# A change to a kernel

A Trainium2 kernel in raw Bass. Each change is traced through the code before it is run; then its result is given, and at the end why.

## The inputs

From the reference program:

~~~python
kernel_name = 'mk_adj_preln_d2_adj_512_130db9'
_drawn_inputs = setup_inputs
def setup_inputs(seed: int = 0):
    np.random.seed(seed)
    _w = jnp.asarray
    def _rec_inputs():
        import jax
        import jax.numpy as jnp
        _gk = jax.random.key(seed)
        x = 7.22e-05 + 1 * jax.random.normal(jax.random.fold_in(_gk, 1), (64, 256, 512), jnp.float32)
        _a = jax.random.bernoulli(jax.random.fold_in(_gk, 2), 0.125, (64, 256, 256))
        _a = jnp.logical_or(_a, jnp.swapaxes(_a, -1, -2))
        _a = jnp.logical_or(_a, jnp.eye(256, dtype=bool))
        _af = _a.astype(jnp.float32)
        _af = _af * jax.random.uniform(jax.random.fold_in(_gk, 3), (64, 256, 256), jnp.float32, 0.05, 1)
        adj = _af
        return x, adj
    x, adj = _rec_inputs()
    def _L0_gnn_setup():
        import jax, jax.numpy as jnp
        import numpy as np
        B, N, D = (8, 2048, 512)
        key = jax.random.key(seed)
        ks = jax.random.split(key, 8)
        scale = 0.5 / np.sqrt(D)
        x = jax.random.normal(ks[0], (B, N, D), dtype=jnp.float32)
        adj = jax.random.uniform(ks[1], (B, N, N), dtype=jnp.float32)
        Wq_w = jax.random.normal(ks[2], (D, D), dtype=jnp.float32) * scale
        Wk_w = jax.random.normal(ks[3], (D, D), dtype=jnp.float32) * scale
        Wv_w = jax.random.normal(ks[4], (D, D), dtype=jnp.float32) * scale
        Wq_b = jnp.zeros((D,), dtype=jnp.float32)
        Wk_b = jnp.zeros((D,), dtype=jnp.float32)
        Wv_b = jnp.zeros((D,), dtype=jnp.float32)
        return {'x': x, 'adj': adj, 'Wq_w': Wq_w, 'Wq_b': Wq_b, 'Wk_w': Wk_w, 'Wk_b': Wk_b, 'Wv_w': Wv_w, 'Wv_b': Wv_b}
    _L0_gnn_all = _L0_gnn_setup()
    _L0_gnn_in = {k: v for k, v in _L0_gnn_all.items() if k in ('Wq_w', 'Wq_b', 'Wk_w', 'Wk_b', 'Wv_w', 'Wv_b', )}
    del _L0_gnn_all
    def _L1_gnn_setup():
        import jax, jax.numpy as jnp
        import numpy as np
        EPS = 1e-06
        key = jax.random.key(seed)
        k1, k2, k3 = jax.random.split(key, 3)
        B, N, F, O = (8, 4096, 512, 512)
        x = jax.random.normal(k1, (B, N, F), dtype=jnp.float32)
        adj = jax.random.uniform(k2, (B, N, N), dtype=jnp.float32)
        W = jax.random.normal(k3, (O, 2 * F), dtype=jnp.float32) * (1.0 / np.sqrt(2 * F))
        return {'x': x, 'adj': adj, 'W': W}
    _L1_gnn_all = _L1_gnn_setup()
    _L1_gnn_in = {k: v for k, v in _L1_gnn_all.items() if k in ('W', )}
    del _L1_gnn_all
    return {
        "x": x,
        "adj": adj,
        "L0_gnn_Wq_w": _L0_gnn_in["Wq_w"],
        "L0_gnn_Wq_b": _L0_gnn_in["Wq_b"],
        "L0_gnn_Wk_w": _L0_gnn_in["Wk_w"],
        "L0_gnn_Wk_b": _L0_gnn_in["Wk_b"],
        "L0_gnn_Wv_w": _L0_gnn_in["Wv_w"],
        "L0_gnn_Wv_b": _L0_gnn_in["Wv_b"],
        "L1_gnn_W": _L1_gnn_in["W"],
    }
def setup_inputs(seed=0):
    import zlib
    import numpy as np
    out = dict(_drawn_inputs(seed))
    spreads = {'L0_gnn_Wq_b': (0.0, 0.1), 'L0_gnn_Wk_b': (0.0, 0.1), 'L0_gnn_Wv_b': (0.0, 0.1)}
    factors = {}
    for name, (base, spread) in spreads.items():
        noise = np.random.default_rng([zlib.crc32(name.encode()), seed]).standard_normal(out[name].shape)
        drawn = base * np.exp(spread * noise) if base else spread * noise
        out[name] = jnp.asarray(drawn.astype(out[name].dtype))
    for name, factor in factors.items():
        out[name] = (out[name] * factor).astype(out[name].dtype)
    return out
~~~

## The kernel

This version passes the check below. Parts that the changes do not touch are left out, as marked.

~~~python
from contextlib import ExitStack
import concourse.bass as bass
from concourse import mybir
F32 = mybir.dt.float32
F32R = mybir.dt.float32r
I32 = mybir.dt.int32
ALU = mybir.AluOpType
ACT = mybir.ActivationFunctionType
AX_X = mybir.AxisListType.X
P = 128
LN_EPS = 1e-5
DEG_EPS = 1e-6
Q = 32
A11, A12, S1, S3, S2, A22, S4 = range(1, 8)
T3, T1, T2, T4, B22, B21, B11 = range(1, 8)
PRODUCTS = (A11, A12, S1, S2, S3, A22, S4)
WEIGHTS = (B11, B21, T1, T2, T3, T4, B22)
ROUNDS = 2
PER_PAIR = len(PRODUCTS) * ROUNDS
X_BANK, Y_BANK, Z_BANK = (4, 2), (5, 6), (7, 3)
KP_BANK, V_BANK, SCORE_BANK = (5, 6, 2, 7), (3, 7, 0, 1), (0, 1)
AZ_BANK, AV_BANK, SUM_BANK = (1, 0, 4, 2), (3, 1, 0, 4), 7
LAST_AZ_BANK, LAST_AV_BANK, LAST_SUM_BANK = (1, 0, 7, 3), (5, 3, 7, 1), 6
TR_BANK, U_BANK, BIAS_BANK = (4, 5, 6, 7), 4, 0
def products_done(p, r):
    return ROUNDS * p + r + 1
def gnn_layers(nc, x, x_t, adj, adj_t, wq, bq, wk, bk, wv_t, bv, w1_t, out):
    graphs, nodes, dim = x.shape
    G = 2
    PAIRS = graphs // G
    NT = nodes // P
    T = G * NT
    DT = dim // P
    N = T * P
# ... lines 35 to 39 left out
    turned_d = nc.dram_tensor("turned_store", (2, G, P // Q, Q, P // Q, DT * NT * Q), F32, kind="Internal").ap()
    n_d = nc.dram_tensor("n_store", (2, P, DT, dim), F32, kind="Internal").ap()
    t_d = nc.dram_tensor("t_store", (2, P, DT, dim), F32, kind="Internal").ap()
    with ExitStack() as ctx:
        def sb(name, shape, dt=F32):
            return ctx.enter_context(nc.sbuf_tensor(name, shape, dt))
        def sem(name):
            return ctx.enter_context(nc.semaphore(name))
# ... lines 48 to 54 left out
        with nc.sbuf_tensor("g_full", [P, 2, 2, N], F32) as g_full:
# ... lines 56 to 59 left out
                  S1: hT_h[:, 0, :], S2: hT_h[:, 1, :], S3: hT_h[:, 2, :], A22: hT_h[:, 3, :]}
        part_l = {A11: g_l[:, 0, :], A12: g_l[:, 1, :], S4: g_l[:, 0, :],
                  S1: hT_l[:, 0, :], S2: hT_l[:, 1, :], S3: hT_l[:, 2, :], A22: hT_l[:, 3, :]}
        kz_h, kz_l = sb("kz_h", [P, 4, 512], F32R), sb("kz_l", [P, 4, 512], F32R)
        v_h, v_l = sb("v_h", [P, T, dim], F32R), sb("v_l", [P, T, dim], F32R)
        w_h, w_l = sb("w_h", [P, G, NT, nodes], F32R), sb("w_l", [P, G, NT, nodes], F32R)
        at_h, at_l = sb("at_h", [P, T, nodes], F32R), sb("at_l", [P, T, nodes], F32R)
        x_in = sb("x_in", [P, T, dim])
        xb = sb("xb", [P, T, dim])
        x1 = sb("x1", [P, T, dim])
        h = sb("h", [P, T, dim])
        y = sb("y", [P, dim])
        adjT = sb("adjT", [P, T, nodes])
        with nc.sbuf_tensor("z_full", [P, ROUNDS, dim], F32) as z_full:
            p0_copy = (z_full[:, 0], z_full[:, 1])
        sum_h, sum_l = sb("sum_h", [P, G, nodes], F32R), sb("sum_l", [P, G, nodes], F32R)
        w = sb("w", [P, G, NT, nodes])
        ha1 = tuple(w[:, r, :, :].rearrange("p t n -> p (t n)") for r in range(ROUNDS))
        adj_in = w[:, :, :, :].rearrange("p g t n -> p (g t) n")
        wb_parts = w[:, :, :, :].rearrange("p g t n -> p g (t n)")
        blocks = sb("blocks", [P, Q // 8, DT, NT, Q])
        turned = sb("turned", [P, G, P // Q, DT, NT, Q])
        adj_last = blocks[:, :, :, :, :].rearrange("p j c t b -> p (j c t b)").rearrange("p (t n) -> p t n", n=nodes)
        turned_w = turned[:, :, :, :, :, :].rearrange("p g i c t b -> p (g i c t b)").rearrange("p (t o) -> p t o", o=dim)
        wh_raw = (x1[:, 0:2, :], x1[:, 2:4, :])
        mix_raw = {B11: wz_raw[0], B21: wz_raw[1], B22: wh_raw[1], T3: wb_parts, T1: wh_raw[0], T2: wh_raw[1], T4: wz_raw[1]}
        at_w = tuple(a[:, :, :].rearrange("p t n -> p (t n)").rearrange("p (k o) -> p k o", o=dim) for a in (at_h, at_l))
        ident = sb("ident", [P, P])
        diagonal = sb("diagonal", [P, P], I32)
        ones = sb("ones", [P, 2], F32R)
        minus_half = sb("minus_half", [P, NT])
# ... lines 91 to 104 left out
        bank = [ctx.enter_context(nc.psum_tensor(f"bank{b}", [P, 512], F32)) for b in range(8)]
# ... lines 106 to 130 left out
        deg_done = sem("deg_done")
        first_psum, first_high, first_split = sem("first_psum"), sem("first_high"), sem("first_split")
        hT_high, hT_split = sem("hT_high"), sem("hT_split")
        combined, part_high, part_split = sem("combined"), sem("part_high"), sem("part_split")
        at_high, at_split = sem("at_high"), sem("at_split")
        kp_half, kp_psum, kp_high, kp_split = sem("kp_half"), sem("kp_psum"), sem("kp_high"), sem("kp_split")
        v_psum, v_high, v_split = sem("v_psum"), sem("v_high"), sem("v_split")
        p_psum, z_summed = sem("p_psum"), sem("z_summed")
        p0_copied, u2_copied, u3_copied = sem("p0_copied"), sem("u2_copied"), sem("u3_copied")
        ha1_done, ha0_done = sem("ha1_done"), sem("ha0_done")
        z_high, z_split = sem("z_high"), sem("z_split")
        score_psum, exp_done = sem("score_psum"), sem("exp_done")
        w_done, w_high, w_split, w_summed = sem("w_done"), sem("w_high"), sem("w_split"), sem("w_summed")
        sum_taken = sem("sum_taken")
        sum_high, sum_split = sem("sum_high"), sem("sum_split")
        sum_psum, sum_inv_done = sem("sum_psum"), sem("sum_inv_done")
        av_psum, x1_done = sem("av_psum"), sem("x1_done")
        az_psum, y_done, x2_done = sem("az_psum"), sem("y_done"), sem("x2_done")
        def steps(engine, first_step, step, last_step, final_step):
            first_step()
            step(1)
            with engine.Fori(2, PAIRS - 1) as i:
                step(i)
            last_step(PAIRS - 1)
            final_step(PAIRS)
        def is_first(i):
            return isinstance(i, int) and i == 1
        def turned_tile(t):
            return turned[:, t // NT, :, :, t % NT, :].rearrange("p i c b -> p c i b")
        def by_blocks(transposed, t):
            return transposed[:, :, t * P:(t + 1) * P].rearrange("p c (i b) -> p c i b", b=Q)
        def quarter(g, k):
            return turned[:, g, :, 2 * k:2 * k + 2, :, :].rearrange("p i c t b -> p i (c t) b")
        def is_last(j):
            return isinstance(j, int) and j == PAIRS - 1
        def staged(j):
            place = xb[:, 0, :] if is_last(j) else y[:, :]
            return place.rearrange("p (i k b) -> p i k b", i=P // Q, b=Q)
        def part_source(j, m):
            return {A11: quarter(0, 0), A12: quarter(0, 1), A22: quarter(1, 1), S3: quarter(1, 0)}.get(m, staged(j))
        def part_blocks(part):
            return part.rearrange("p (k i b) -> p i k b", i=P // Q, b=Q)
        def split_w(engine, i, g):
            engine.wait_ge(w_high, G * i + g + 1)
            engine.tensor_tensor(w_l[:, g], w[:, g], w_h[:, g].bitcast(F32), ALU.subtract).then_inc(w_split, 1)
        def fold_w(engine, i, g):
            engine.wait_ge(w_split, G * i + g + 1)
            engine.tensor_tensor(w[:, g, 0, :], w[:, g, 0, :], w[:, g, 1, :], ALU.add).then_inc(w_summed, 1)
        block = ctx.enter_context(nc.Block())
        @block.sync
        def _(sp):
            def load_x(i):
                sp.dma_start(x_in[:, :, :], x_d[i]).then_inc(x_loaded, 16)
            def load_adjT(i):
                sp.dma_start(adjT[:, :, :], adjT_d[i]).then_inc(adjT_loaded, 16)
            def store_blocks(k, g, blocks_done, count, stored):
                sp.wait_ge(blocks_done, count)
                sp.dma_start(turned_d[k, g].rearrange("i a j n -> (i a) (j n)"),
                             blocks[:, :, :, :, :].rearrange("p j c t b -> p (j c t b)")).then_inc(stored[g], 16)
            def load_turned(k, g, moved):
                for jj in range(P // Q):
                    sp.dma_start(turned[jj * Q:(jj + 1) * Q, g].rearrange("a i c t b -> a i (c t b)"),
                                 turned_d[k, g, :, :, jj].rearrange("i a n -> a i n")).then_inc(moved[g], 16)
            def move_g(j):
                for g in range(G):
                    store_blocks(1, g, g_turned, T * j + NT * (g + 1), g_stored)
                    sp.wait_ge(g_stored[g], 16 * (j + 1))
                    load_turned(1, g, g_moved)
            def store_t(k, done):
                sp.wait_ge(mix_split, done)
                sp.dma_start(t_d[0, :, 2 * k:2 * k + 2, :], at_w[0].bitcast(F32)).then_inc(t_stored, 16)
                sp.dma_start(t_d[1, :, 2 * k:2 * k + 2, :], at_w[1].bitcast(F32)).then_inc(t_stored, 16)
            def load_t(k):
                half = slice(2 * k, 2 * k + 2)
                sp.dma_start(n_h[:, half, :].bitcast(F32), t_d[0, :, half, :]).then_inc(t_loaded[k], 16)
                sp.dma_start(n_l[:, half, :].bitcast(F32), t_d[1, :, half, :]).then_inc(t_loaded[k], 16)
            def load_n(j, p):
                half = slice(2 * (p - 2), 2 * (p - 1))
                sp.wait_ge(p_psum, PER_PAIR * j + products_done(p, 1))
                sp.dma_start(n_h[:, half, :].bitcast(F32), n_d[0, :, half, :]).then_inc(n_loaded[p - 2], 16)
                sp.dma_start(n_l[:, half, :].bitcast(F32), n_d[1, :, half, :]).then_inc(n_loaded[p - 2], 16)
            def load_adj(i):
                sp.wait_ge(sum_split, i)
                sp.dma_start(adj_in, adj_d[i]).then_inc(adj_loaded, 16)
            def store_out(j, src):
                for t in range(T):
                    sp.wait_ge(x2_done, T * j + t + 1)
                    sp.dma_start(out_d[j, t], src[:, t, :]).then_inc(out_stored[t], 16)
            for o in range(DT):
# ... lines 220 to 224 left out
                if o == 1:
                    sp.dma_start(bq_c[:, :], bq.rearrange("(t p) -> p t", p=P),
                                 allow_slow_non_contiguous=True).then_inc(bias_loaded, 16)
                    sp.dma_start(bk_c[:, :], bk.rearrange("(t p) -> p t", p=P),
                                 allow_slow_non_contiguous=True).then_inc(bias_loaded, 16)
            sp.dma_start(bv_b[:, :], bv.rearrange("(a d) -> a d", a=1).to_broadcast([P, dim])).then_inc(bv_loaded, 16)
            sp.dma_start(turned_w, wv_t.rearrange("(t p) o -> p t o", p=P)).then_inc(wv_loaded, 16)
# ... lines 232 to 279 left out
            def last_step(i):
                j = i - 1
                sp.wait_ge(kp_half, i + 1)
                load_t(0)
                move_g(j)
                sp.wait_ge(kp_psum, DT * (i + 1))
                load_t(1)
                move_g(i)
                sp.dma_start(adj_last, adj_d[i]).then_inc(adj_loaded, 16)
                store_out(j, x1)
            def final_step(i):
                store_out(i - 1, x_in)
# ... lines 292 to 295 left out
        def _(pool):
# ... lines 297 to 304 left out
            def scale_and_shift(n, i, g):
                tiles = slice(NT * g, NT * g + NT)
                pool.wait_ge(moments_done[n], 2 * (G * i + g + 1))
                pool.tensor_tensor(rs[n][:, 0, tiles], var_eps[n][:, tiles], minus_half[:, :],
                                   ALU.pow).then_inc(rstd_done[n], 1)
                pool.wait_ge(rstd_done[n], 2 * (G * i + g) + 1)
                pool.tensor_tensor(half_rstd[n][:, tiles], rs[n][:, 0, tiles], minus_half[:, :],
                                   ALU.mult).then_inc(rstd_done[n], 1)
                pool.wait_ge(rstd_done[n], 2 * (G * i + g) + 2)
                pool.tensor_tensor(rs[n][:, 1, tiles], mean_sum[n][:, tiles], half_rstd[n][:, tiles],
                                   ALU.mult).then_inc(shift_done[n], 1)
            def add_bv(i, t):
                if t == 0:
                    pool.wait_ge(x_loaded, 16 * (i + 1))
                pool.tensor_tensor(xb[:, t, :], x_in[:, t, :], bv_b[:, :], ALU.add).then_inc(xb_done, 1)
            def low_hT(i, t):
                pool.wait_ge(hT_high, T * (i - 1) + t + 1)
                pool.tensor_tensor(by_blocks(hT_l, t), turned_tile(t), by_blocks(hT_h, t).bitcast(F32),
                                   ALU.subtract).then_inc(hT_split, 1)
            def low_part(j, m):
                pool.wait_ge(part_high, 7 * j + m)
                pool.tensor_tensor(part_blocks(part_l[m]), part_source(j, m), part_blocks(part_h[m]).bitcast(F32),
                                   ALU.subtract).then_inc(part_split, 1)
            def low_mix(m):
                hi, lo = at_w if m in (T1, T2) else (mix_h[m][:, :, :], mix_l[m][:, :, :])
                pool.wait_ge(mix_high, m)
                pool.tensor_tensor(lo, mix_raw[m], hi.bitcast(F32), ALU.subtract).then_inc(mix_split, 1)
            def mix(dst, a, b):
                pool.tensor_tensor(dst, a, b, ALU.subtract).then_inc(mixed, 1)
            def low_sum(i):
                pool.wait_ge(sum_high, i)
                pool.tensor_tensor(sum_l[:, :, :], w[:, :, 0, :], sum_h[:, :, :].bitcast(F32),
                                   ALU.subtract).then_inc(sum_split, 1)
            def low_at(i):
                pool.wait_ge(at_high, i + 1)
                pool.tensor_tensor(at_l[:, :, :], adjT[:, :, :], at_h[:, :, :].bitcast(F32),
                                   ALU.subtract).then_inc(at_split, 1)
            def begin(i):
                for t in range(T):
                    pool.wait_ge(x1_done, T * (i - 1) + t + 1)
                    add_bv(i, t)
                    if t in (1, 2):
                        scale_and_shift(1, i - 1, t - 1)
            pool.wait_ge(consts, 2)
            pool.tensor_copy(ones[:, :], y[:, 0:2]).then_inc(consts, 1)
            for g in range(G):
                scale_and_shift(0, 0, g)
            pool.wait_ge(bv_loaded, 16)
            pool.wait_ge(setup_psum, DT + 1)
# ... lines 354 to 376 left out
            def step(i):
                j = i - 1
                begin(i)
                if is_first(i):
                    low_mix(T4)
                split_w(pool, i, 0)
                fold_w(pool, i, 0)
                scale_and_shift(0, i + 1, 0)
                low_part(j, A11)
                low_part(j, A12)
                scale_and_shift(0, i + 1, 1)
                low_part(j, S1)
                low_part(j, S3)
                split_w(pool, i, 1)
                fold_w(pool, i, 1)
                for m in (S2, A22, S4):
                    low_part(j, m)
                low_sum(i)
                for t in range(T):
                    low_hT(i + 1, t)
                low_at(i)
            def last_step(i):
                j = i - 1
                begin(i)
                split_w(pool, i, 0)
                low_part(j, A11)
                low_part(j, A12)
                split_w(pool, i, 1)
                for m in (S1, S3, S2, A22):
                    low_part(j, m)
                scale_and_shift(1, i, 0)
                low_part(j, S4)
                scale_and_shift(1, i, 1)
            def final_step(i):
                j = i - 1
                low_part(j, A11)
                low_part(j, A12)
                for m in (S1, S3, S2):
                    low_part(j, m)
                low_at(j)
                low_part(j, A22)
                low_part(j, S4)
            steps(pool, first_step, step, last_step, final_step)
        @block.tensor
        def _(pe):
            def product(dst, terms, start=True, stop=True, more=False):
                for n, (lh, ll, rh, rl) in enumerate(terms):
                    first, last = start and n == 0, stop and n == len(terms) - 1
                    pe.matmul(dst, lh, rh, start=first, stop=False, skip_group_check=more)
                    pe.matmul(dst, lh, rl, start=False, stop=False, skip_group_check=more)
                    mm = pe.matmul(dst, ll, rh, start=False, stop=last, skip_group_check=more)
                return mm
            def turn_first(dt):
                for t in range(T):
                    mm = pe.transpose(bank[TR_BANK[dt]][:, t * P:(t + 1) * P], h[:, t, dt * P:(dt + 1) * P], ident[:, :])
                mm.then_inc(first_psum, 1)
            for o in range(DT):
                if o == DT - 1:
# ... lines 435 to 439 left out
                for t in range(DT):
                    mm = pe.matmul(bank[t][:, :], xb[:, o, t * P:(t + 1) * P], x1[:, o, :],
                                   start=(o == 0), stop=(o == DT - 1))
                    if o == DT - 1:
                        mm.then_inc(setup_psum, 1)
            pe.wait_ge(consts, 2)
            pe.wait_ge(parts_done, 2 * DT + 1)
            pe.wait_ge(first_split, 1)
            ones_f = y[:, 0:P]
            pe.matmul(bank[U_BANK][:, :], ones_f, wb_parts[:, 0, :], start=True, stop=True).then_inc(setup_psum, 1)
            pe.wait_ge(n_split, 1)
            for t in range(DT):
                pe.matmul(bank[BIAS_BANK][:, t:t + 1], wb_parts[:, 1, t * P:(t + 1) * P], ones_f[:, 0:1], start=True, stop=True)
            pe.matmul(bank[BIAS_BANK][:, DT:DT + 1], ones_f, sums[:, 0:1], start=True, stop=True).then_inc(setup_psum, 1)
            def kp(i, dt, half):
                cols = slice(dt * P, (dt + 1) * P)
                mm = product(bank[KP_BANK[dt]][:, :],
                             [(n_h[:, c, cols], n_l[:, c, cols], hT_h[:, c, :], hT_l[:, c, :])
                              for c in range(2 * half, 2 * half + 2)], start=half == 0, stop=half == 1)
                if half == 1:
                    mm.then_inc(kp_psum, 1)
                elif dt == DT - 1:
                    mm.then_inc(kp_half, 1)
            def first_kp():
                pe.wait_ge(first_split, DT)
                pe.wait_ge(n_split, 2)
                kp(0, 0, 0)
                kp(0, 1, 0)
                pe.wait_ge(n_split, DT)
                kp(0, 0, 1)
                kp(0, 1, 1)
                for dt in range(2, DT):
                    for half in range(2):
                        kp(0, dt, half)
# ... lines 474 to 488 left out
            def scores(i, g):
                queries = slice(g * nodes, (g + 1) * nodes)
                for kt in range(NT):
# ... lines 492 to 497 left out
                        product(dst, terms[:-1], stop=False)
                        pe.wait_ge(kp_split, DT * (i + 1))
                        product(dst, terms[-1:], start=False)
                    else:
                        mm = product(dst, terms)
                mm.then_inc(score_psum, 1)
            def v(i, t):
                if t >= 2:
                    pe.wait_ge(w_done, G * i + t - 1)
                rows = slice(t * P, (t + 1) * P)
                product(bank[V_BANK[t]][:, :], [(hT_h[:, c, rows], hT_l[:, c, rows], wv_h[:, c, :], wv_l[:, c, :])
                                                for c in range(DT)]).then_inc(v_psum, 1)
            def sum_weights(i, dst):
                pe.wait_ge(sum_split, i)
                every, all_ones = bank[dst][:, :], ones[:, 0:1].to_broadcast([P, P])
                pe.matmul(every, all_ones, sum_h[:, :, :].rearrange("p g n -> p (g n)"), start=True, stop=False)
                mm = pe.matmul(every, all_ones, sum_l[:, :, :].rearrange("p g n -> p (g n)"), start=False, stop=True)
                mm.then_inc(sum_psum, 1)
            def sum_direct(i, dst):
                pe.wait_ge(w_split, G * (i + 1))
                every, all_ones = bank[dst][:, :].rearrange("p (g n) -> p g n", g=G), ones[:, 0:1].to_broadcast([P, P])
                for n, part in enumerate((w_h, w_l)):
                    for c in range(NT):
                        mm = pe.matmul(every, all_ones, part[:, :, c, :], start=(n == 0 and c == 0),
                                       stop=(n == 1 and c == NT - 1))
                mm.then_inc(sum_psum, 1)
            def av(i, t, dst):
                g, qt = divmod(t, NT)
                if qt == 0:
                    pe.wait_ge(v_split, T * i + NT * (g + 1))
                    pe.wait_ge(w_split, G * i + g + 1)
                cols = slice(qt * P, (qt + 1) * P)
                product(bank[dst][:, :],
                        [(w_h[:, g, c, cols], w_l[:, g, c, cols], v_h[:, NT * g + c, :], v_l[:, NT * g + c, :])
                         for c in range(NT)]).then_inc(av_psum, 1)
            def strassen(j, p, r):
                part, weight = PRODUCTS[p], WEIGHTS[p]
                dst = {0: X_BANK, 1: Y_BANK, 2: Z_BANK, 3: X_BANK, 4: X_BANK, 5: X_BANK, 6: Z_BANK}[p][r]
                rows = [slice(c * ROUNDS * P + r * P, c * ROUNDS * P + (r + 1) * P) for c in range(2)]
                product(bank[dst][:, :],
                        [(part_h[part][:, rows[c]], part_l[part][:, rows[c]], mix_h[weight][:, c, :], mix_l[weight][:, c, :])
                         for c in range(2)], start=p < 3, more=p in (3, 4, 5, 6)).then_inc(p_psum, 1)
            def az(j, t, dst):
                g, it = divmod(t, NT)
                rows = slice(it * P, (it + 1) * P)
                product(bank[dst][:, :],
                        [(at_h[:, c, rows], at_l[:, c, rows], kz_h[:, c, :], kz_l[:, c, :])
                         for c in range(NT * g, NT * (g + 1))]).then_inc(az_psum, 1)
# ... lines 546 to 560 left out
            def layer0(i):
                j = i - 1
                all_kp(i)
                pe.wait_ge(x1_done, T * j + 1)
                v(i, 0)
                pe.wait_ge(x1_done, T * (j + 1))
                for g in range(G):
                    scores(i, g)
                for t in range(1, T):
                    v(i, t)
            def step(i):
                j = i - 1
                layer0(i)
                pe.wait_ge(part_split, 7 * j + A11)
                if is_first(i):
                    pe.wait_ge(mix_split, T4)
                    pe.wait_ge(b_split, 3)
                strassen(j, 0, 0)
                strassen(j, 0, 1)
                pe.wait_ge(part_split, 7 * j + A12)
                strassen(j, 1, 0)
                strassen(j, 1, 1)
                pe.wait_ge(part_split, 7 * j + S1)
                pe.wait_ge(t_loaded[0], 32 * (j + 1))
                pe.wait_ge(v_split, T * i + 2)
                strassen(j, 2, 0)
                strassen(j, 2, 1)
                pe.wait_ge(part_split, 7 * j + S2)
                pe.wait_ge(t_loaded[1], 32 * (j + 1))
                pe.wait_ge(p0_copied, ROUNDS * j + 1)
# ... lines 591 to 601 left out
                az(j, 1, AZ_BANK[1])
                pe.wait_ge(part_split, 7 * j + A22)
                pe.wait_ge(u3_copied, ROUNDS * j + 1)
                strassen(j, 5, 0)
                pe.wait_ge(u3_copied, ROUNDS * j + 2)
                strassen(j, 5, 1)
                pe.wait_ge(part_split, 7 * j + S4)
                pe.wait_ge(ha1_done, ROUNDS * j + 1)
                strassen(j, 6, 0)
# ... lines 611 to 625 left out
            def last_step(i):
# ... lines 627 to 630 left out
                for t in range(1, T):
                    av(i, t, LAST_AV_BANK[t])
                pe.wait_ge(part_split, 7 * j + A11)
                strassen(j, 0, 0)
                strassen(j, 0, 1)
                pe.wait_ge(part_split, 7 * j + A12)
                pe.wait_ge(x1_done, T * i + 1)
                strassen(j, 1, 0)
                pe.wait_ge(sum_inv_done, i + 1)
                strassen(j, 1, 1)
                pe.wait_ge(part_split, 7 * j + S1)
                pe.wait_ge(t_loaded[0], 32 * (j + 1))
                pe.wait_ge(x1_done, T * i + 3)
                strassen(j, 2, 0)
                strassen(j, 2, 1)
                pe.wait_ge(part_split, 7 * j + S2)
                pe.wait_ge(t_loaded[1], 32 * (j + 1))
                pe.wait_ge(p0_copied, ROUNDS * j + 1)
# ... lines 649 to 659 left out
                az(j, 1, LAST_AZ_BANK[1])
                pe.wait_ge(part_split, 7 * j + A22)
                pe.wait_ge(u3_copied, ROUNDS * j + 1)
                strassen(j, 5, 0)
                pe.wait_ge(u3_copied, ROUNDS * j + 2)
                strassen(j, 5, 1)
                pe.wait_ge(part_split, 7 * j + S4)
                pe.wait_ge(ha1_done, ROUNDS * j + 1)
                strassen(j, 6, 0)
# ... lines 669 to 675 left out
            def final_step(i):
                j = i - 1
                pe.wait_ge(part_split, 7 * j + A11)
                strassen(j, 0, 0)
                strassen(j, 0, 1)
                pe.wait_ge(part_split, 7 * j + A12)
                strassen(j, 1, 0)
                strassen(j, 1, 1)
                pe.wait_ge(part_split, 7 * j + S1)
                pe.wait_ge(x2_done, T * j - 1)
                strassen(j, 2, 0)
                pe.wait_ge(x2_done, T * j)
                strassen(j, 2, 1)
                pe.wait_ge(part_split, 7 * j + S2)
                pe.wait_ge(p0_copied, ROUNDS * j + 1)
                strassen(j, 3, 0)
# ... lines 692 to 700 left out
                az(j, 1, AZ_BANK[1])
                pe.wait_ge(part_split, 7 * j + A22)
                pe.wait_ge(u3_copied, ROUNDS * j + 1)
                strassen(j, 5, 0)
                pe.wait_ge(u3_copied, ROUNDS * j + 2)
                strassen(j, 5, 1)
                pe.wait_ge(part_split, 7 * j + S4)
                pe.wait_ge(ha1_done, ROUNDS * j + 1)
                strassen(j, 6, 0)
# ... lines 710 to 716 left out
        def _(act):
            def high(dst, src, full, count, done):
                act.wait_ge(full, count)
                nc.scalar.activation(dst, src, ACT.Copy).then_inc(done, 1)
            def relu_norm(n, src, i, t):
                if t % NT == 0:
                    act.wait_ge(shift_done[n], G * i + t // NT + 1)
                nc.scalar.activation(h[:, t, :], src[:, t, :], ACT.Relu, bias=rs[n][:, 1, t:t + 1],
                                     scale=rs[n][:, 0, t:t + 1]).then_inc(h_done[n], 1)
            def high_hT(i, t):
                if t % NT == 0:
                    act.wait_ge(h_moved[t // NT], 64 * i)
                nc.scalar.activation(by_blocks(hT_h, t), turned_tile(t), ACT.Copy).then_inc(hT_high, 1)
            def high_mix(m):
                dst = at_w[0] if m in (T1, T2) else mix_h[m][:, :, :]
                nc.scalar.activation(dst, mix_raw[m], ACT.Copy).then_inc(mix_high, 1)
            for t in range(T):
                relu_norm(0, x_in, 0, t)
# ... lines 735 to 740 left out
            def high_kp(i, dt):
                act.wait_ge(kp_psum, DT * i + dt + 1)
                nc.scalar.activation(kz_h[:, dt, :], bank[KP_BANK[dt]][:, :], ACT.Identity,
                                     bias=kp_bias[:, dt:dt + 1]).then_inc(kp_high, 1)
            def exp(i, g):
                act.wait_ge(score_psum, G * i + g + 1)
                for kt in range(NT):
                    keys = bank[SCORE_BANK[g]][:, kt * nodes:(kt + 1) * nodes]
                    nc.scalar.activation(keys, keys, ACT.Exp, bias=key_bias[:, NT * g + kt:NT * g + kt + 1]).then_inc(exp_done, 1)
            def high_v(i, t):
                high(v_h[:, t, :], bank[V_BANK[t]][:, :], v_psum, T * i + t + 1, v_high)
            def high_w(i, g):
                act.wait_ge(w_done, G * i + g + 1)
                nc.scalar.activation(w_h[:, g], w[:, g], ACT.Copy).then_inc(w_high, 1)
            def high_sum(i):
                act.wait_ge(w_summed, G * i)
                nc.scalar.activation(sum_h[:, :, :], w[:, :, 0, :], ACT.Copy).then_inc(sum_high, 1)
            def high_part(j, m):
                nc.scalar.activation(part_blocks(part_h[m]), part_source(j, m), ACT.Copy).then_inc(part_high, 1)
            def copy_p0(j, r):
                act.wait_ge(p_psum, PER_PAIR * j + products_done(0, r))
                nc.scalar.activation(p0_copy[r], bank[X_BANK[r]][:, :], ACT.Copy).then_inc(p0_copied, 1)
            def copy_u3(j, r):
                act.wait_ge(p_psum, PER_PAIR * j + products_done(4, r))
                nc.scalar.activation(ha1[r], bank[X_BANK[r]][:, :], ACT.Copy).then_inc(u3_copied, 1)
            def copy_u2(j, r):
                act.wait_ge(p_psum, PER_PAIR * j + products_done(3, r))
                nc.scalar.activation(u2[r], bank[X_BANK[r]][:, :], ACT.Copy).then_inc(u2_copied, 1)
            def high_z(j, t):
                g, r = divmod(t, NT)
                if g == 0:
                    high(kz_h[:, t, :], bank[Y_BANK[r]][:, :], z_summed, ROUNDS * j + r + 1, z_high)
                else:
                    high(kz_h[:, t, :], bank[X_BANK[r]][:, :], p_psum, PER_PAIR * j + products_done(5, r), z_high)
            def high_at(i):
                nc.scalar.activation(at_h[:, :, :], adjT[:, :, :], ACT.Copy).then_inc(at_high, 1)
            def first_step():
                act.wait_ge(bias_columns_done, 2)
# ... lines 779 to 781 left out
                for m in (B21, B11):
                    nc.scalar.activation(mix_h[m][:, :, :], mix_raw[m], ACT.Copy).then_inc(b_high, 1)
                act.wait_ge(mixed, 1)
                high_mix(T3)
# ... lines 786 to 838 left out
            def step(i):
# ... lines 840 to 847 left out
                act.wait_ge(combined, 4 * j + 1)
                high_part(j, S1)
                act.wait_ge(combined, 4 * j + 2)
                high_part(j, S3)
                relu_norm(0, x_in, i + 1, 2)
                relu_norm(0, x_in, i + 1, 3)
                high_v(i, 3)
                act.wait_ge(sum_psum, i)
                copy_p0(j, 0)
                copy_p0(j, 1)
                act.wait_ge(combined, 4 * j + 3)
                high_part(j, S2)
                high_part(j, A22)
                high_z(j, 0)
                high_z(j, 1)
                act.wait_ge(combined, 4 * j + 4)
                act.wait_ge(p_psum, PER_PAIR * j + products_done(0, 1))
                high_part(j, S4)
                copy_u2(j, 0)
                copy_u2(j, 1)
                act.wait_ge(z_split, T * j + NT)
                high_sum(i)
                act.wait_ge(sum_split, i)
                copy_u3(j, 0)
                copy_u3(j, 1)
                high_z(j, 2)
                high_z(j, 3)
                act.wait_ge(p_psum, PER_PAIR * j + products_done(5, 1))
                for t in range(T):
                    high_hT(i + 1, t)
                act.wait_ge(adjT_loaded, 16 * (i + 1))
# ... lines 879 to 944 left out
        def _(dve):
            def low(dst, src, high_part, high_done, count, done):
                dve.wait_ge(high_done, count)
                nc.vector.tensor_tensor(dst, src, high_part.bitcast(F32), ALU.subtract).then_inc(done, 1)
            def turn(t, done):
                nc.vector.transpose(blocks[:, :, :, t % NT, :].rearrange("p j c b -> p c j b"),
                                    h[:, t, :].rearrange("p (c j b) -> p c j b", c=DT, b=Q)).then_inc(done, 1)
            def turn_h(i, g):
                dve.wait_ge(h_done[0], T * i + NT * (g + 1))
                if g:
                    dve.wait_ge(h_stored[0], 16 * i)
                for t in range(NT * g, NT * (g + 1)):
                    turn(t, h_turned)
            def turn_g(j, g):
                dve.wait_ge(h_done[1], T * j + NT * (g + 1))
                if g:
                    dve.wait_ge(g_stored[0], 16 * (j + 1))
                for t in range(NT * g, NT * (g + 1)):
                    turn(t, g_turned)
            def tile_stats(n, src, t):
                nc.vector.bn_stats(stats[n][:, t, :], src[:, t, :]).then_inc(stats_done[n], 1)
            def moments(n, i, g):
                tiles = slice(NT * g, NT * g + NT)
                dve.wait_ge(stats_done[n], T * i + NT * (g + 1))
                nc.vector.tensor_tensor(mean_sum[n][:, tiles], stats[n][:, tiles, 1], stats[n][:, tiles, 4],
                                        ALU.add).then_inc(moments_done[n], 1)
                for t in range(NT * g, NT * g + NT):
                    nc.vector.bn_aggr(mean_var[n][:, t, :], stats[n][:, t, :]).then_inc(aggr_done[n], 1)
                dve.wait_ge(aggr_done[n], T * i + NT * (g + 1))
                nc.vector.tensor_scalar(var_eps[n][:, tiles], mean_var[n][:, tiles, 1], LN_EPS, None,
                                        ALU.add).then_inc(moments_done[n], 1)
            def layer0_stats(i, g):
                dve.wait_ge(x_loaded, 16 * (i + 1))
                for t in range(NT * g, NT * (g + 1)):
                    tile_stats(0, x_in, t)
                moments(0, i, g)
            def degrees(i):
                dve.wait_ge(adj_loaded, 16 * (i + 1))
                nc.vector.tensor_reduce(deg[:, :], adj_last if is_last(i) else adj_in, AX_X, ALU.add).then_inc(deg_done, 1)
                dve.wait_ge(deg_done, 3 * i + 1)
                nc.vector.tensor_scalar(deg[:, :], deg[:, :], DEG_EPS, None, ALU.max).then_inc(deg_done, 1)
                dve.wait_ge(deg_done, 3 * i + 2)
                nc.vector.reciprocal(deg_inv[:, :], deg[:, :]).then_inc(deg_done, 1)
            def key_bias_of(i, t, ahead=True):
                if t % NT == 0:
                    dve.wait_ge(h_done[0], T * i + t + NT)
                if ahead and t == 0:
                    dve.wait_ge(exp_done, T * i)
                nc.vector.tensor_tensor_reduce(h[:, t, :], h[:, t, :], u_b[:, :], 1.0, bqk[:, 0:1],
                                               ALU.mult, ALU.add, key_bias[:, t:t + 1]).then_inc(key_bias_done, 1)
# ... lines 995 to 1023 left out
            def low_kp(i, dt):
                dve.wait_ge(kp_high, DT * i + dt + 1)
                nc.vector.scalar_tensor_tensor(out=kz_l[:, dt, :], in0=bank[KP_BANK[dt]][:, :],
                                               scalar=kp_bias[:, dt:dt + 1], in1=kz_h[:, dt, :].bitcast(F32),
                                               op0=ALU.add, op1=ALU.subtract).then_inc(kp_split, 1)
            def low_hT(i, t):
                dve.wait_ge(hT_high, T * (i - 1) + t + 1)
                nc.vector.tensor_tensor(by_blocks(hT_l, t), turned_tile(t), by_blocks(hT_h, t).bitcast(F32),
                                        ALU.subtract).then_inc(hT_split, 1)
            def weigh(i, g):
                if g == 0:
                    dve.wait_ge(adjT_loaded, 16 * (i + 1))
                dve.wait_ge(exp_done, T * i + NT * (g + 1))
                nc.vector.tensor_tensor(w[:, g], bank[SCORE_BANK[g]][:, :].rearrange("p (t n) -> p t n", n=nodes),
                                        adjT[:, NT * g:NT * (g + 1), :], ALU.mult).then_inc(w_done, 1)
            def low_v(i, t):
                low(v_l[:, t, :], bank[V_BANK[t]][:, :], v_h[:, t, :], v_high, T * i + t + 1, v_split)
            def combine(dst, a, b, op):
                nc.vector.tensor_tensor(dst, a, b, op).then_inc(combined, 1)
            def combine_s1(j):
                dve.wait_ge(g_moved[1], 64 * (j + 1))
                combine(staged(j), quarter(1, 0), quarter(1, 1), ALU.add)
            def combine_s3(j):
                dve.wait_ge(combined, 4 * j + 1)
                combine(quarter(1, 0), quarter(0, 0), quarter(1, 0), ALU.subtract)
            def combine_s2(j):
                dve.wait_ge(part_split, 7 * j + S1)
                combine(staged(j), staged(j), quarter(0, 0), ALU.subtract)
            def combine_s4(j):
                dve.wait_ge(part_split, 7 * j + S2)
                combine(staged(j), quarter(0, 1), staged(j), ALU.subtract)
            def sum_z(j, r):
                dve.wait_ge(p_psum, PER_PAIR * j + products_done(1, r))
                dve.wait_ge(p0_copied, ROUNDS * j + r + 1)
                nc.vector.tensor_tensor(bank[Y_BANK[r]][:, :], bank[Y_BANK[r]][:, :], p0_copy[r], ALU.add).then_inc(z_summed, 1)
            def low_z(j, t):
                g, r = divmod(t, NT)
                low(kz_l[:, t, :], bank[(Y_BANK if g == 0 else X_BANK)[r]][:, :], kz_h[:, t, :], z_high, T * j + t + 1, z_split)
            def sum_ha1(j, r):
                dve.wait_ge(u3_copied, ROUNDS * j + r + 1)
                nc.vector.tensor_tensor(ha1[r], bank[Z_BANK[r]][:, :], ha1[r], ALU.add).then_inc(ha1_done, 1)
            def sum_ha0(j, r):
                dve.wait_ge(p_psum, PER_PAIR * j + products_done(6, r))
                dve.wait_ge(u2_copied, ROUNDS * j + r + 1)
                nc.vector.tensor_tensor(u2[r], bank[Z_BANK[r]][:, :], u2[r], ALU.add).then_inc(ha0_done, 1)
            def layer1_result(j, t, az_bank, place):
                g, r = divmod(t, NT)
                dve.wait_ge(az_psum, T * j + t + 1)
                if t == 0:
                    dve.wait_ge(part_split, 7 * j + S4)
                else:
                    dve.wait_ge(x2_done, T * j + t)
                dve.wait_ge(*((ha0_done, ROUNDS * j + r + 1) if g == 0 else (ha1_done, ROUNDS * j + r + 1)))
                nc.vector.scalar_tensor_tensor(out=bank[az_bank][:, :], in0=bank[az_bank][:, :],
                                               scalar=deg_inv[:, t:t + 1], in1=(u2, ha1)[g][r],
                                               op0=ALU.mult, op1=ALU.add).then_inc(y_done, 1)
                dve.wait_ge(y_done, T * j + t + 1)
                nc.vector.scalar_tensor_tensor(out=place[:, t, :], in0=bank[az_bank][:, :], scalar=0.0, in1=place[:, t, :],
                                               op0=ALU.max, op1=ALU.add).then_inc(x2_done, 1)
            def layer0_result(i, t, av_bank, dst, free=None):
                dve.wait_ge(xb_done, T * i + t + 1)
                dve.wait_ge(av_psum, T * i + t + 1)
                if free is not None:
                    dve.wait_ge(out_stored[t], free)
                nc.vector.scalar_tensor_tensor(out=dst[:, t, :], in0=bank[av_bank][:, :],
                                               scalar=sum_inv[:, t:t + 1], in1=xb[:, t, :],
                                               op0=ALU.mult, op1=ALU.add).then_inc(x1_done, 1)
            def layer1_stats(i, t, src):
                dve.wait_ge(x1_done, T * i + t + 1)
                tile_stats(1, src, t)
            def sum_inverses(i, sum_bank, key_biases):
# ... lines 1095 to 1101 left out
                dve.wait_ge(sum_taken, 2 * i + 1)
                nc.vector.tensor_reduce(sums[:, :], own, AX_X, ALU.add).then_inc(sum_taken, 1)
                dve.wait_ge(sum_taken, 2 * i + 2)
                nc.vector.reciprocal(sum_inv[:, :], sums[:, :]).then_inc(sum_inv_done, 1)
                dve.wait_ge(sum_inv_done, i + 1)
            def finish_layer0(i, av_banks, dst, free):
                layer0_result(i, 0, av_banks[0], dst, free)
                layer1_stats(i, 0, dst)
                layer0_result(i, 1, av_banks[1], dst, free)
                layer0_result(i, 2, av_banks[2], dst, free)
                layer1_stats(i, 1, dst)
                moments(1, i, 0)
                layer0_result(i, 3, av_banks[3], dst, free)
                layer1_stats(i, 2, dst)
                layer1_stats(i, 3, dst)
                moments(1, i, 1)
            def low_b(m):
                low(mix_l[m][:, :, :], mix_raw[m], mix_h[m][:, :, :], b_high, m - T4, b_split)
# ... lines 1120 to 1149 left out
            def layer0(i):
                j = i - 1
                degrees(j)
                dve.wait_ge(h_stored[1], 16 * i)
                dve.wait_ge(hT_split, T * i)
                turn_g(j, 0)
                for dt in range(DT):
                    low_kp(i, dt)
                turn_g(j, 1)
                low_v(i, 0)
                weigh(i, 0)
            def step(i):
# ... lines 1162 to 1180 left out
                combine_s4(j)
                dve.wait_ge(part_split, 7 * j + A22)
                turn_h(i + 1, 1)
                key_bias_of(i + 1, 0)
# ... lines 1185 to 1200 left out
            def last_step(i):
# ... lines 1202 to 1215 left out
                low_z(j, 0)
                sum_z(j, 1)
                low_z(j, 1)
                dve.wait_ge(h_done[1], T * i + NT)
                dve.wait_ge(g_stored[1], 16 * (j + 1))
                turn(0, g_turned)
                dve.wait_ge(part_split, 7 * j + S4)
                turn(1, g_turned)
                turn_g(i, 1)
                sum_ha1(j, 0)
                sum_ha1(j, 1)
                low_z(j, 2)
                low_z(j, 3)
                dve.wait_ge(deg_done, 3 * (j + 1))
                sum_ha0(j, 0)
                layer1_result(j, 0, LAST_AZ_BANK[0], x1)
                sum_ha0(j, 1)
                layer1_result(j, 1, LAST_AZ_BANK[1], x1)
                combine_s1(i)
                combine_s3(i)
                layer1_result(j, 2, LAST_AZ_BANK[2], x1)
                layer1_result(j, 3, LAST_AZ_BANK[3], x1)
                combine_s2(i)
            def final_step(i):
                j = i - 1
                sum_z(j, 0)
                sum_z(j, 1)
                low_z(j, 0)
                low_z(j, 1)
                combine_s4(j)
                degrees(j)
                sum_ha1(j, 0)
# ... lines 1248 to 1258 left out
_OUT = (64, 256, 512)
def kernel(**inputs):
# ... lines 1261 to 1272 left out
    args = [nc.dram_tensor(name, a.shape, F32, kind="ExternalInput").ap() for name, a in arrays.items()]
    out = nc.dram_tensor("out", _OUT, F32, kind="ExternalOutput").ap()
# ... lines 1275 to 1278 left out
~~~

## The check

Each version is built for the chip and then run in the instruction-level simulator with its race detector on. The run must end, and the outputs must be finite and agree with the reference within bounds. A version can fail by a data race, a semaphore race, a deadlock, NaN or inf, wrong values, a read of memory that it has not written, or a refusal by the build. The simulator fills memory that was never written with NaN and refuses most reads of bytes that still belong to an earlier tile.

## Change 1, to the kernel above

~~~diff
--- before.py
+++ after.py
@@ -72,7 +72,8 @@
         adjT = sb("adjT", [P, T, nodes])
         with nc.sbuf_tensor("z_full", [P, ROUNDS, dim], F32) as z_full:
             p0_copy = (z_full[:, 0], z_full[:, 1])
-        sum_h, sum_l = sb("sum_h", [P, G, nodes], F32R), sb("sum_l", [P, G, nodes], F32R)
+        sum_both = sb("sum_both", [P, 2, G, nodes], F32R)
+        sum_parts, HALF = sum_both[:, 0], P // 2
         w = sb("w", [P, G, NT, nodes])
         ha1 = tuple(w[:, r, :, :].rearrange("p t n -> p (t n)") for r in range(ROUNDS))
         adj_in = w[:, :, :, :].rearrange("p g t n -> p (g t) n")
@@ -143,6 +144,7 @@
         w_done, w_high, w_split, w_summed = sem("w_done"), sem("w_high"), sem("w_split"), sem("w_summed")
         sum_taken = sem("sum_taken")
         sum_high, sum_split = sem("sum_high"), sem("sum_split")
+        sum_moved, sum_folded = sem("sum_moved"), sem("sum_folded")
         sum_psum, sum_inv_done = sem("sum_psum"), sem("sum_inv_done")
         av_psum, x1_done = sem("av_psum"), sem("x1_done")
         az_psum, y_done, x2_done = sem("az_psum"), sem("y_done"), sem("x2_done")
@@ -331,10 +333,16 @@
                 pool.tensor_tensor(lo, mix_raw[m], hi.bitcast(F32), ALU.subtract).then_inc(mix_split, 1)
             def mix(dst, a, b):
                 pool.tensor_tensor(dst, a, b, ALU.subtract).then_inc(mixed, 1)
+            def fold_rows(i):
+                pool.wait_ge(sum_moved, i)
+                pool.tensor_tensor(w[0:HALF, :, 0, :], w[0:HALF, :, 0, :], w[0:HALF, :, 1, :],
+                                   ALU.add).then_inc(sum_folded, 1)
             def low_sum(i):
+                pool.wait_ge(part_split, 7 * i)
                 pool.wait_ge(sum_high, i)
-                pool.tensor_tensor(sum_l[:, :, :], w[:, :, 0, :], sum_h[:, :, :].bitcast(F32),
+                pool.tensor_tensor(sum_parts[HALF:P], w[0:HALF, :, 0, :], sum_parts[0:HALF].bitcast(F32),
                                    ALU.subtract).then_inc(sum_split, 1)
+                pool.wait_ge(sum_split, i)
             def low_at(i):
                 pool.wait_ge(at_high, i + 1)
                 pool.tensor_tensor(at_l[:, :, :], adjT[:, :, :], at_h[:, :, :].bitcast(F32),
@@ -389,8 +397,10 @@
                 low_part(j, S3)
                 split_w(pool, i, 1)
                 fold_w(pool, i, 1)
-                for m in (S2, A22, S4):
-                    low_part(j, m)
+                low_part(j, S2)
+                low_part(j, A22)
+                fold_rows(i)
+                low_part(j, S4)
                 low_sum(i)
                 for t in range(T):
                     low_hT(i + 1, t)
@@ -510,8 +520,7 @@
             def sum_weights(i, dst):
                 pe.wait_ge(sum_split, i)
                 every, all_ones = bank[dst][:, :], ones[:, 0:1].to_broadcast([P, P])
-                pe.matmul(every, all_ones, sum_h[:, :, :].rearrange("p g n -> p (g n)"), start=True, stop=False)
-                mm = pe.matmul(every, all_ones, sum_l[:, :, :].rearrange("p g n -> p (g n)"), start=False, stop=True)
+                mm = pe.matmul(every, all_ones, sum_parts.rearrange("p g n -> p (g n)"), start=True, stop=True)
                 mm.then_inc(sum_psum, 1)
             def sum_direct(i, dst):
                 pe.wait_ge(w_split, G * (i + 1))
@@ -753,8 +762,11 @@
                 act.wait_ge(w_done, G * i + g + 1)
                 nc.scalar.activation(w_h[:, g], w[:, g], ACT.Copy).then_inc(w_high, 1)
             def high_sum(i):
+                act.wait_ge(sum_folded, i)
+                nc.scalar.activation(sum_parts[0:HALF], w[0:HALF, :, 0, :], ACT.Copy).then_inc(sum_high, 1)
+            def move_rows(i):
                 act.wait_ge(w_summed, G * i)
-                nc.scalar.activation(sum_h[:, :, :], w[:, :, 0, :], ACT.Copy).then_inc(sum_high, 1)
+                nc.scalar.activation(w[0:HALF, :, 1, :], w[HALF:P, :, 0, :], ACT.Copy).then_inc(sum_moved, 1)
             def high_part(j, m):
                 nc.scalar.activation(part_blocks(part_h[m]), part_source(j, m), ACT.Copy).then_inc(part_high, 1)
             def copy_p0(j, r):
@@ -860,6 +872,7 @@
                 high_part(j, A22)
                 high_z(j, 0)
                 high_z(j, 1)
+                move_rows(i)
                 act.wait_ge(combined, 4 * j + 4)
                 act.wait_ge(p_psum, PER_PAIR * j + products_done(0, 1))
                 high_part(j, S4)
@@ -1228,8 +1241,8 @@
                 low_z(j, 3)
                 dve.wait_ge(deg_done, 3 * (j + 1))
                 sum_ha0(j, 0)
+                sum_ha0(j, 1)
                 layer1_result(j, 0, LAST_AZ_BANK[0], x1)
-                sum_ha0(j, 1)
                 layer1_result(j, 1, LAST_AZ_BANK[1], x1)
                 combine_s1(i)
                 combine_s3(i)
~~~

### Trace

1. The hunks, in order.
 - Allocation: `sum_h`, `sum_l` (each `[P, G, nodes]`) become `sum_both [P, 2, G, nodes]` F32R, with `sum_parts = sum_both[:, 0]` and `HALF = 64`.
 - Two new semaphores, `sum_moved` and `sum_folded`.
 - Pool gains `fold_rows`. `low_sum` now writes rows 64..127 of `sum_parts` from rows 0..63 and has two extra waits.
 - Pool `step`: the S2/A22/S4 loop is unrolled with `fold_rows(i)` before S4.
 - PE `sum_weights`: two matmuls become one.
 - Act: `high_sum` covers 64 rows behind `sum_folded`; new `move_rows` copies `w[64:128, :, 0, :]` to `w[0:64, :, 1, :]`, called after `high_z(j, 1)`.
 - DVE `last_step`: `sum_ha0(j, 1)` moves ahead of `layer1_result(j, 0, ...)`.

2. Space and shape. Old: 2 × 2 × 256 × 4 = 4096 bytes per partition; new: 2·2·256·4 = 4096, so there is no growth. `sum_parts` has free dims g (step 256) and n (step 1), so "p g n -> p (g n)" gives 512 contiguous columns: one bank, N = 512. Partitions come from dim 0 in `sum_parts[HALF:P]` and `w[0:HALF, ...]`, as the Trainium skill's SBUF page demands. `sum_both[:, 1]` is never touched, which is harmless. Whether an unprinted line still names `sum_h` cannot be read; the printed uses are all replaced.

3. Arithmetic. After `fold_w` for g = 0, 1, `w[p, g, 0, :]` holds tile 0 plus tile 1 for all 128 rows. `move_rows` puts rows 64..127 into `w[0:64, g, 1, :]`; `fold_rows` adds them to rows 0..63. `high_sum` rounds that into `sum_parts[0:64]`, and `low_sum` puts the remainder into `sum_parts[64:128]`. A ones matmul over 128 rows adds highs and lows together, the same total as the old two matmuls. `start=True, stop=True` is right for a single matmul that overwrites its bank. All 128 rows are written before `sum_split`, so nothing unwritten is read.

4. Does `move_rows` overwrite bytes of `w[0:64, :, 1, :]` still wanted? Readers there are `high_w` (feeds `w_high`, awaited by `split_w`), `split_w` (feeds `w_split`, awaited by `fold_w`) and `fold_w`, which increments `w_summed`. `move_rows` waits for `w_summed` ≥ G·i. At i = 1 that is 2: both folds of step 1, provided the unprinted `first_step` folds nothing, which the old `high_sum` wait of the same count presumes too. At i = 2 it is 4, at i = 30 it is 60. All readers are finished by then.

5. The chain on Pool and Act. `move_rows` → `sum_moved` i → `fold_rows` → `sum_folded` i → `high_sum` → `sum_high` i → `low_sum` → `sum_split` i. Each semaphore rises by one per step from 1, and each has one incrementing engine. Every read-after-write on `w` crosses a wait. `fold_rows` rewrites `w[0:64, :, 0, :]`, whose other half `move_rows` read; the ranges differ and the read is done in any case.

6. Could GpSimd cores run out of step, since `low_sum` reads rows 0..63 and writes rows 64..127? The GPSIMD page warns that consecutive Pool instructions do not order the cores. The inputs come from `fold_rows` and `high_sum`, both behind semaphores. `pool.wait_ge(part_split, 7 * i)` stands before it: at i = 1, j = 0 the seven `low_part` calls have raised the count to 7, so S4 is complete. `pool.wait_ge(sum_split, i)` stands after it, so `low_hT` starts only when it has landed. Both inputs start at partition 0, so the two-input quadrant concern does not arise; the output starts at 64. The Trainium skill does not say that a Pool output may not start at another quadrant than its inputs. The same holds for the Act copy from 64 to 0; starts at 0 and 64 are quadrant boundaries.

7. Overwriting `sum_parts` in the next step. `high_sum(i)` comes after `act.wait_ge(sum_psum, i)`. `sum_psum` is 1 after step 0's sum and reaches i after the sum of step i−1, so PE has finished reading. `low_sum` inherits this through `sum_high`.

8. Later tenants of `w`. `copy_u3` writes `ha1` (over `w`) after `act.wait_ge(sum_split, i)`; `load_adj(i)` waits for the same count. `sum_split` i follows `low_sum`, hence `fold_rows` and `move_rows`. Both writers are ordered behind the new accesses.

9. Is there a new cycle? Pool at `fold_rows(i)` needs Act past `high_z(j, 0)` and `high_z(j, 1)`. Those need `sum_z`, which needs products 0 and 1 and `p0_copied`. Could `sum_z` or the DVE work before it need something Pool does after `fold_rows`? Part of the DVE's `step` is left out. The printed DVE waits, `part_split` S2 and A22, are met by calls that precede `fold_rows`. In the old order S4's `low_part` waited for Act's `high_part(j, S4)`, which already followed both `high_z` calls; so nothing from S4 onward on Pool could have been a prerequisite of `high_z`, or the passing version would have locked. `fold_rows` sits exactly before that S4, so it adds no such demand.

10. Act's side. `move_rows` waits on `w_summed` 2i, whose folds come on Pool before S2, and Act's preceding `high_z` already needs only earlier work. `high_sum` waits on `sum_folded`, which needs only `move_rows`, earlier on Act. `high_part(j, S4)` does not wait on Pool's fold, and Pool's S4 follows `fold_rows`, which is satisfied by then. No loop closes.

11. The DVE swap. `sum_ha0(j, 1)` waits for `p_psum` product (6, 1) and `u2_copied`. Does PE need `layer1_result(j, 0)` before that product? Its bank is `Z_BANK[1]` = 3, last read by `sum_ha1(j, 1)`, which runs earlier. The lines around `strassen(j, 6, 1)` are left out; on bank grounds `az(j, 0)` uses bank 1 and `az(j, 1)` bank 0, and `az(j, 2)`, `az(j, 3)` use 7 and 3, freed by `sum_ha0`, not by `layer1_result(j, 0)`. `layer1_result(j, 0)` waits for `ha0_done` ≥ 2j + 1, and `layer1_result(j, 1)` for 2j + 2, both incremented by DVE in order. `u2[1]` and `u2[0]` are separate tiles, so the results are unchanged; the order of `ha0_done` increments is unchanged too.

12. Weighing. No printed line yields a fault. The riskiest new access is the cross-quadrant Pool write in `low_sum`, closed by `pool.wait_ge(part_split, 7 * i)`, `pool.wait_ge(sum_high, i)` and the trailing `pool.wait_ge(sum_split, i)`. Residual doubt lies in the unprinted PE tail of `last_step` and in how the build views shifted partitions. The forecast is a pass.

Verdict before the run: it passes the check (chance of passing: 86 in 100).

### Result

The version passed the check. It also gave the right result on a Trainium2 chip.

## Why change 1 passed

A near version failed with a data race:

~~~text
RaceCondition: Serialization hazard (Pool instruction with Q7 core 4 writing SBUF partitions 64-79 then Pool instruction with Q7 core 0 writing SBUF partitions 64-79): the earlier instruction is Pool instruction #68 and engine Pool is only synchronized with Pool instructions through #67 when the current instruction issues; two Q7 cores both reading, or both writing, the same 16 SBUF partitions at the same time can corrupt data and hang the Pool engine (seen on trn2 hardware). Make the Pool engine wait for the earlier instruction's completion before it issues the current one.
Earlier instruction:
[cut]
~~~

From that version to this one:

~~~diff
--- before.py
+++ after.py
@@ -339,7 +339,9 @@
                                    ALU.add).then_inc(sum_folded, 1)
             def low_sum(i):
+                pool.wait_ge(part_split, 7 * i)
                 pool.wait_ge(sum_high, i)
                 pool.tensor_tensor(sum_parts[HALF:P], w[0:HALF, :, 0, :], sum_parts[0:HALF].bitcast(F32),
                                    ALU.subtract).then_inc(sum_split, 1)
+                pool.wait_ge(sum_split, i)
             def low_at(i):
                 pool.wait_ge(at_high, i + 1)
~~~

The place that could most easily break is `low_sum`. It writes `sum_parts[HALF:P]`, an operand starting at partition 64. By the settled rule, Pool cores are counted from the operand's start partition, so core 0 writes partitions 64-79 here. In `low_part`, whose operands start at 0, core 4 writes 64-79. The Trainium skill's GPSIMD page says consecutive Pool instructions are no barrier between cores, so the two cores can write the same 16 partitions at once.

`pool.wait_ge(part_split, 7 * i)` prevents this. At i = 1 it demands 7, so `low_part(j, S4)`, issued just before, has completed. `pool.wait_ge(sum_split, i)` stands on the other side, where `low_hT(i + 1, t)` writes partitions 64-79 with core 4 next. By the printed lines that side is ordered even without it: `low_hT` waits for `hT_high`, which Act raises for that step only after its own `act.wait_ge(sum_split, i)`.

The near version lacks exactly those two lines. Its message reports core 4 writing 64-79 and then core 0 writing 64-79, with Pool synchronized only through #67 and #68 not yet awaited. The message names no source line; #68 is likely the S4 `low_part`, and the later instruction likely `low_sum`. `pool.wait_ge(sum_high, i)` orders the inputs but not that write. A version lacking only the trailing wait was not run.

The trace in hindsight. The forecast was right. Step 6 decided it: it quoted both added waits and counted 7 at i = 1. It did not see what the first one guards, nor that `hT_high` already holds `low_hT` back without the second. It treated the risk as stale inputs and then as a quadrant shift; the real risk is core 0 and core 4 both writing partitions 64-79. Step 12 repeats "cross-quadrant Pool write" but names the right lines. Step 7 on the sum of step 0, and step 4 on `first_step` folding nothing, rest on left-out lines. Step 11 guesses that `u2[0]` and `u2[1]` are separate, since that definition is left out, and does not see the lines around `strassen(j, 6, 1)`. The pass and the chip's right result settle the doubts about shifted partitions and the `last_step` tail for this kernel.

To carry over. When a Pool compute instruction's output starts at a partition other than 0, map its cores from that start, and check for a completion wait between it and each neighbouring Pool instruction that writes the same 16 partitions with a different core, both before and after.
